# A change to a kernel

A Trainium2 kernel in raw Bass. Each change is traced through the code before it is run; then its result is given, and at the end why.

## The inputs

From the reference program:

~~~python
kernel_name = 'mk_macaron_d2_jaxref_r8_595ff7'
~~~

The reference program's inputs, by name, type and shape:

~~~text
L0_attn_x: float32 [4, 1024, 128]
L0_attn_Wq: float32 [128, 128]
L0_attn_Wk: float32 [128, 128]
L0_attn_Wv: float32 [128, 128]
L0_attn_Wo: float32 [128, 128]
L0_attn_norm_w: float32 [128]
L0_ffn_Wg: float32 [128, 8]
L0_ffn_W1: float32 [8, 128, 256]
L0_ffn_W2: float32 [8, 256, 128]
L1_attn_key_in: float32 [256, 4, 128]
L1_attn_value_in: float32 [256, 4, 128]
L1_attn_ln_g: float32 [128]
L1_attn_ln_b: float32 [128]
L1_attn_Wu: float32 [256, 128]
L1_attn_bu: float32 [256]
L1_attn_Wv: float32 [256, 128]
L1_attn_bv: float32 [256]
L1_attn_Wb: float32 [128, 128]
L1_attn_bb: float32 [128]
L1_attn_qqw: float32 [128]
L1_attn_qqb: float32 [128]
L1_attn_qkw: float32 [128]
L1_attn_qkb: float32 [128]
L1_attn_lqw: float32 [128]
L1_attn_lqb: float32 [128]
L1_attn_lkw: float32 [128]
L1_attn_lkb: float32 [128]
L1_attn_Wo: float32 [128, 256]
L1_attn_bo: float32 [128]
L1_attn_w_rel: float32 [127]
L1_ffn_Wr: float32 [8, 128]
L1_ffn_W1: float32 [8, 128, 512]
L1_ffn_b1: float32 [8, 512]
L1_ffn_W2: float32 [8, 512, 128]
L1_ffn_b2: float32 [8, 128]
~~~

## The kernel

This version passes the check below. Parts that the changes do not touch are left out, as marked.

~~~python
from contextlib import ExitStack
import concourse.bass as bass
from concourse import mybir
F32 = mybir.dt.float32
BF16 = mybir.dt.bfloat16
F16 = mybir.dt.float16
I32 = mybir.dt.int32
ALU = mybir.AluOpType
ACT = mybir.ActivationFunctionType
AX = mybir.AxisListType.X
ds = bass.ds
P = 128
# ... lines 13 to 16 left out
C_STRICT = 256
C_BACK = C_STRICT + 64
# ... lines 19 to 23 left out
def program(nc, d, out):
    B, L, D = d["x"].shape
    T = B * L
# ... lines 27 to 36 left out
    with ctx:
# ... lines 38 to 64 left out
        arena = sb("arena", [P, 11520])
# ... lines 66 to 69 left out
        strict, back = (consts[:, i:i + P // 2].bitcast(BF16) for i in (C_STRICT, C_BACK))
# ... lines 71 to 123 left out
        UNITS = T // P + E
        PAIRS = {k: HALVES[k] * UNITS // 2 for k in HALVES}
        SLOT_TILES = {k: 2 * n for k, n in PAIRS.items()}
        BODY = 8
        YRING = 4
        TOK = 16
# ... lines 130 to 146 left out
        assert UNITS % BODY == 0
        starts = sb("starts", [1, 2, UNITS])
        tcmp = {k: rt[0:1, 2:5, :].rearrange("p a b -> p (a b)")[:, 0:h * UNITS * E]
                .rearrange("p (h t e) -> p h t e", h=h, e=E) for k, h in HALVES.items()}
        tsum = {k: rt[0:1, 5, 0:2 * h * UNITS].rearrange("p (a h t) -> p a h t", a=2, h=h) for k, h in HALVES.items()}
        pair_e = sb("pair_e", [1, 2 * UNITS // BODY], I32)
# ... lines 153 to 183 left out
        def load_w2(sp):
            sp.wait_ge(*ln0.at("turned", NS))
            sp.wait_ge(*moe0.at("xrow", 16 * B))
# ... lines 187 to 367 left out
        def ln_tensor(pe, s, after, early=None):
# ... lines 369 to 392 left out
        def ln_scalar(act, s, after=None, behind=None, early=None):
            def norms(i):
                for g, (a, b) in enumerate(s["groups"]):
# ... lines 396 to 431 left out
                        behind(i)
                return [lambda i=i: rows(i) for i in range(NS)]
            norms(0)
            following = [a // TPS for a, b in s["groups"]] if s["halves"] else []
            for i in range(NS):
                if i + 1 < NS and i + 1 not in following:
                    norms(i + 1)
                evict(i)
                if i + 1 in following:
                    norms(i + 1)
            if after is not None:
                after(NS - 2)
                after(NS - 1)
        warm_sem = sem("table_warm")
        warmed = [0]
        def warm(act, function):
            warmed[0] += 1
            c = warmed[0]
            nc.scalar.activation(eps[:, c:c + 1], eps[:, 0:1], function).then_inc(warm_sem, 1)
        R_P, R_GRID, R_KEPT, R_V, R_W, R_INC, R_A, R_B, R_C, R_D, R_K1 = range(11)
        def v3(i):
            return rt[:, i, :].rearrange("p (t e) -> p t e", e=E)
        def over_e(a):
            return a.unsqueeze(2).to_broadcast([P, NT, E])
        def over_t(a):
            return a.unsqueeze(1).to_broadcast([P, NT, E])
        QUAD = 4
        FLIGHT = 4
        RINGS = dict(xT=2, act=2, low=2, down=4, y=2)
        RING = 2
        SEARCH = 15
        GROUP = NT // B
        ROUND = 12582912.0
        loaded = [sem(f"loaded{b}") for b in range(B)]
        gathered = [sem(f"gathered{k}") for k in range(BODY)]
        ystored = [sem(f"ystored{k}") for k in range(YRING)]
        brought = [sem(f"brought{k}") for k in range(TOK)]
        GATHERED, YSTORED, BROUGHT = ([[0] for i in range(n)] for n in (BODY, YRING, TOK))
        xdram, ydram = {}, {}
        def tiles_of(t):
            return 1 if t % (UNITS // 2) == UNITS // 2 - 1 else 2
        def gathered_by(s, t):
            return gathered[t % BODY], GATHERED[t % BODY][s["index"]] + \
# ... lines 475 to 481 stand in the diff
                mine = [t for t in range(PAIRS[k]) if t % BODY == i]
                GATHERED[i].append(GATHERED[i][-1] + sum(16 * tiles_of(t) for t in mine))
            for i in range(YRING):
                YSTORED[i].append(YSTORED[i][-1] + 16 * len(range(i, PAIRS[k], YRING)))
            for i in range(TOK):
                BROUGHT[i].append(BROUGHT[i][-1] + 16 * len(range(i, k * NT, ring)) * (i < ring))
        xhl = arena[:, 0:4096].bitcast(BF16).rearrange("p (t c) -> p t c", c=2 * P)
        lo_hot = [arena[:, 4096 + 1024 * i:5120 + 1024 * i].bitcast(F16).rearrange("p (c t) -> p c t", t=PART)
                  for i in range(2)]
        hi_hot = arena[:, 6144:6144 + NSLOT * PART // 2].bitcast(F16).rearrange("p (c t) -> p c t", t=PART)
        hi_tok = [arena[:, 6784 + NSLOT * PART // 2 * i:6784 + NSLOT * PART // 2 * (i + 1)].bitcast(F16)
                  .rearrange("p (c t) -> p c t", t=PART) for i in range(2)]
        ysb = arena[:, 4096:4096 + YRING * W].rearrange("p (k j n) -> p k j n", k=YRING, j=2)
        ytok = rt[:, 0:8, :].rearrange("p a (k n) -> p (a k) n", n=P)
        def moe(stage, ln, index, FC, w1, w2, wr, bias, top2, order, lg=None, ahead=4, ring=TOK, back=None, amid=None):
            K, n = (2 if top2 else 1), SLOT_TILES[2 if top2 else 1]
            s = layer_sems("moe", dict(logits=1, exp=1, ptT=2 - K, count=(2 - K) * (SEARCH + 1), thr=2 - K,
                                       prefix=3 - K, placed=3, cols=2 - K, xrow=16 * B, cast=n // 2 * bias,
                                       xhi=(2 - K) * (n // 2), onehot=2 * K,
                                       inv=2 * K, idx=K, half=(K - 1) * NT, turned=n // 2, up=n // 2, gelu=n // 2 * bias, comb=NT,
                                       **{q: RINGS[q] + n // 2 for q in RINGS}))
            s["route"] = sem(f"{stage}_route")
            s.base["route"] = 0
# ... lines 505 to 510 stand in the diff
            def take(words):
                nonlocal o
                o += words
                return turned[:, o - words:o]
            rows = take(2 * BODY * P)
            s["xs"] = rows.rearrange("p (t c) -> p t c", c=P) if K == 1 else \
                rows.bitcast(BF16).rearrange("p (t c) -> p t c", c=2 * P)
            s["hh"], s["hl16"] = (take(2 * FC * W).bitcast(BF16).rearrange("p (k n) -> p k n", k=4) for i in range(2))
            s["h32"] = take(2 * FC * W).rearrange("p (k n) -> p k n", k=2)
            s["xT_t"] = rt[:, 6:8, :].bitcast(BF16)
            return s
        def moe_tensor(pe, s, weights=(), biases=False):
            FC, K, tiles = s["FC"], s["K"], s["tiles"]
            router = bank[6]
            if s["ln"] is not None:
                ln_tensor(pe, s["ln"], ln_logits(pe, s["ln"], s["wr"], K)).then_inc(s["logits"], 1)
            pe.wait_ge(ld["consts"], 16)
            if biases:
                gau_bias(pe)
            if not s["top2"]:
                pe.wait_ge(*s.at("route", s["mark"]["p"]))
                for k in range(2):
                    last = nc.tensor.transpose(bank[7][:, P * k:P * k + P], rt[:, R_P, P * k:P * k + P], ident)
                last.then_inc(s["ptT"], 1)
                for mark in s["mark"]["counts"]:
                    pe.wait_ge(*s.at("route", mark))
                    nc.tensor.matmul(bank[7][:, 256:260], same_expert, count_in, start=True, stop=True)\
                        .then_inc(s["count"], 1)
                pe.wait_ge(*s.at("route", s["mark"]["above"]))
                nc.tensor.matmul(bank[7][:, 256:257], same_expert, count_in[:, 0:1], start=True, stop=True)\
                    .then_inc(s["count"], 1)
                pe.wait_ge(*s.at("route", s["mark"]["goal"]))
                for k in range(2):
                    last = nc.tensor.transpose(bank[7][:, 260 + E * k:260 + E * k + E], thr_in[:, k, :], ident[0:E, 0:E])
                last.then_inc(s["thr"], 1)
                pe.wait_ge(*s.at("route", s["mark"]["ties"]))
                nc.tensor.matmul(router[:, 0:256], back, eqb, start=True, stop=False)
                nc.tensor.matmul(router[:, 0:256], ones_bf[:], inc, start=False, stop=True).then_inc(s["prefix"], 1)
            pe.wait_ge(*s.at("placed", 1))
            nc.tensor.matmul(within(K), strict, all_tiles(K), start=True, stop=True)
            nc.tensor.matmul(total(K), ones_bf[:], all_tiles(K), start=True, stop=True)\
                .then_inc(s["prefix"], 1)
            for q in range(2 * K):
                pe.wait_ge(*s.at("onehot", q + 1))
                for t in range(PART):
                    last = nc.tensor.matmul(by_slot[q // 2], lo_hot[q % 2][:, :, t], hi_tok[q % 2][:, 0:UNITS, t],
# ... lines 557 to 559 left out
            pairs = s["pairs"]
# ... lines 561 to 564 left out
            def packed(c):
                return pe.value_load(pair_e[0:1, ds(c, 1)], min_val=0, max_val=E ** BODY - 1)
            PER = 2
            def expert(packs, k):
                found = []
                for unit in range(PER * k, PER * k + PER):
                    e = (packs[unit // BODY] // E ** (unit % BODY)) % E
                    found.append((pe.snap(e * (FC * P)), pe.snap(e * P) if s["bias"] else None))
                return found
            def turn(t):
                k, js = t % BODY, js_of(t)
                pe.wait_ge(*gathered_by(s, t))
                pe.wait_ge(*s.at("xT", t + 1))
                if K == 1:
                    for j in js:
                        last = nc.tensor.transpose(bank[7 * (k % 2)][:, P * j:P * j + P], s["xs"][:, 2 * (k % BODY) + j], ident)
                else:
                    o = bank[7 * (k % 2)][:].bitcast(BF16)
                    for h in range(2):
                        for j in js:
                            last = nc.tensor.transpose(o[:, W * h + P * j:W * h + P * j + P],
                                                       s["xs"][:, 2 * (k % BODY) + j, P * h:P * h + P], ident_bf[:])
# ... lines 587 to 602 left out
            def down(t, e):
                k, r, js = t % BODY, t % 2, js_of(t)
# ... lines 605 to 620 left out
            def known(t):
                if len(packs) * BODY < PER * (t + 1):
# ... lines 623 to 631 left out
            for t in range(pairs):
                if t + 3 < pairs:
                    turn(t + 3)
                if t + 2 < pairs:
# ... lines 636 to 638 left out
        def moe_scalar(act, s, meanwhile=None, late=()):
            FC = s["FC"]
# ... lines 641 to 669 left out
            if s["bias"]:
                act.wait_ge(ld["consts2"], 64)
                for c in range(2 * s["pairs"] // BODY):
                    pack = act.value_load(pair_e[0:1, ds(c, 1)], min_val=0, max_val=E ** BODY - 1)
                    for k in range(BODY // 2):
                        biased(BODY // 2 * c + k, [act.snap((pack // E ** unit) % E * FC) for unit in (2 * k, 2 * k + 1)])
            else:
                for t in range(s["pairs"]):
                    plain(t, t % 4)
        within, total = (lambda K, i=i: bank[7][:, NMAX - i * E * HALVES[K]:NMAX - (i - 1) * E * HALVES[K]] for i in (2, 1))
        by_slot = bank[7][:, 0:UNITS], bank[5][:, 0:UNITS]
# ... lines 681 to 685 left out
        def moe_credits(dve, s):
            for i, (q, ring) in enumerate(RINGS.items()):
                nc.vector.memset(credit[:, 20 + i:21 + i], 0.0).then_inc(s[q], ring)
            for q, ring in RINGS.items():
                dve.wait_ge(*s.at(q, ring))
        def moe_vector(dve, s, early=None, late=None):
# ... lines 692 to 793 left out
            for h in range(H):
                g = slice(E * h, E * (h + 1))
                done(nc.vector.tensor_scalar(before[:, g], within(K)[:, g], float(P * UNITS * h - 1), None, ALU.add))
# ... lines 797 to 805 left out
            for k, pick in enumerate(picks):
# ... lines 807 to 815 left out
            def tokens(h):
                dve.wait_ge(*s.at("inv", 2 * h + 2))
                nc.vector.tensor_scalar(token[:, UNITS * h:UNITS * (h + 1)], by_slot[h], T / 2, None, ALU.add).then_inc(s["idx"], 1)
            for q in range(2 * K):
# ... lines 820 to 825 left out
                done(nc.vector.tensor_tensor(hi_hot[:, 0:UNITS], iota[:, UNITS * h:UNITS * (h + 1)],
                                             hi.to_broadcast([P, UNITS, PART]), ALU.is_equal))
                done(nc.vector.tensor_tensor(hi_tok[q % 2][:, 0:UNITS], hi_hot[:, 0:UNITS],
                                             token_no[K][:, part].unsqueeze(1).to_broadcast([P, UNITS, PART]), ALU.mult))
# ... lines 830 to 832 left out
            pairs = s["pairs"]
            compared, summed = tcmp[K], tsum[K]
            done(nc.vector.tensor_tensor(compared, starts[:, 1:2].unsqueeze(3).to_broadcast([1, H, UNITS, E]),
                                         end[0:1].rearrange("p (h e) -> p h e", h=H).unsqueeze(2)
                                         .to_broadcast([1, H, UNITS, E]), ALU.is_ge))
            done(nc.vector.tensor_reduce(summed[:, 0], compared, AX, ALU.add))
            done(nc.vector.tensor_scalar(summed[:, 1], summed[:, 0], float(E - 1), None, ALU.min))
            done(nc.vector.tensor_tensor(summed[:, 0], summed[:, 1], starts[:, 0:1].to_broadcast([1, H, UNITS]), ALU.mult))
            packed = summed[:, 1].rearrange("p h t -> p (h t)")[:, 0:H * UNITS // BODY]
            done(nc.vector.tensor_reduce(packed, summed[:, 0].rearrange("p h (c k) -> p (h c) k", k=BODY), AX, ALU.add))
            nc.vector.tensor_copy(pair_e[:, 0:H * UNITS // BODY], packed).then_inc(s["placed"], 2)
# ... lines 844 to 858 left out
            def copy_turned(t):
                k = t % BODY
# ... lines 861 to 875 left out
            def low(t):
                k, r = t % BODY, t % 2
                dve.wait_ge(*s.at("act", t + 1 + RING))
                if s["bias"]:
                    dve.wait_ge(*s.at("cast", t + 1))
                nc.vector.tensor_tensor(s["hl16"][:, k % 4], s["h32"][:, r], s["hh"][:, k % 4], ALU.subtract)\
                    .then_inc(s["low"], 1)
            def finish(t):
                k, turns = t % BODY, t // YRING
                dve.wait_ge(*s.at("down", t + 1 + RINGS["down"]))
                dve.wait_ge(ystored[k % YRING], YSTORED[k % YRING][s["index"]] + 16 * turns)
                nc.vector.tensor_copy(ysb[:, k % YRING], bank[5 + k % 2][:, 0:W].rearrange("p (j n) -> p j n", j=2))\
                    .then_inc(s["y"], 1)
            if early is not None:
                early(dve)
            copy_turned(0)
            copy_turned(1)
            cast(0)
            low(0)
            copy_turned(2)
            for t in range(pairs):
                if t + 1 < pairs:
                    cast(t + 1)
                if t + 3 < pairs:
                    copy_turned(t + 3)
                if t + 1 < pairs:
                    low(t + 1)
                finish(t)
                for i in s["amid"].get(t + 1, ()):
                    combine_one(dve, s, i)
            if late is not None:
                late(dve)
        def result(s, n):
            k, i = n // QUAD % s["K"], n % QUAD
            quad = n // (QUAD * s["K"])
            return s["order"][QUAD * quad + i], k, QUAD * quad + i
        def combine_one(dve, s, n):
            K, ring = s["K"], s["ring"]
            t, k, nth = result(s, n)
            dve.wait_ge(brought[n % ring], BROUGHT[n % ring][s["index"]] + 16 * (n // ring + 1))
            if k:
                dve.wait_ge(*s.at("half", nth + 1))
            at = place(K, t)
            nc.vector.scalar_tensor_tensor(x[:, t, :], ytok[:, n % ring], small[:, 3 + k, at:at + 1], x[:, t, :],
                                           ALU.mult, ALU.add).then_inc(s["comb" if k == K - 1 else "half"], 1)
# ... lines 921 to 926 stand in the diff
                    t, _, nth = result(s, n)
                    dve.wait_ge(*s.at("comb", nth + 1))
                    next_stats([t])
            if K == 2 and next_stats is not None:
                for i in range(QUAD * quad, QUAD * (quad + 1)):
                    dve.wait_ge(*s.at("comb", i + 1))
                    next_stats([s["order"][i]])
        def combine_all(dve, s, next_ln=None, last=None):
            if next_ln is None:
                for n in range(sum(len(a) for a in s["amid"].values()), s["K"] * NT):
                    combine_one(dve, s, n)
                return
            groups = next_ln["groups"]
            halves = ln_halves if next_ln["halves"] else ln_rows
            blocks = lambda g: halves(dve, next_ln, range(groups[g][0] // TPS, groups[g][1] // TPS))
            counted = 0
            def count(tiles):
                nonlocal counted
                ln_stats(next_ln, tiles)
                counted += len(tiles)
            def behind():
                for g, (a, b) in enumerate(groups[:-1]):
                    while counted < b:
                        yield
                    yield from moments_by_steps(dve, next_ln, g)
                    if 1 <= g < len(groups) - (1 if next_ln["rows"] else 2):
                        yield from blocks(g - 1)
            chain = behind()
            for quad in range(NT // QUAD):
                combine(dve, s, quad, count, chain)
            finish_steps(chain)
            lows = iter(()) if next_ln["rows"] else blocks(len(groups) - 3)
            for step, _ in enumerate(moments_by_steps(dve, next_ln, len(groups) - 1)):
                if step % 6 == 5:
                    next(lows, None)
            finish_steps(lows)
            if last is not None:
                last(dve)
            if not next_ln["rows"]:
                for g in (len(groups) - 2, len(groups) - 1):
                    finish_steps(blocks(g))
        def rows_sync(sp, s):
            rows = s["xdram"].rearrange("(t p) c -> p t c", p=P)
# ... lines 970 to 977 left out
        def moe_sync(sp, s):
            for t in range(s["pairs"]):
# ... lines 980 to 982 left out
        def moe_pool(pool, s, meanwhile=None):
# ... lines 984 to 988 left out
            for t in range(s["pairs"]):
                if t % (UNITS // 2) == 0:
                    pool.wait_ge(*s.at("idx", 1 + t // (UNITS // 2)))
                if t >= s["ahead"]:
                    pool.wait_ge(*s.at("turned", t - s["ahead"] + 1))
                for j in range(tiles_of(t)):
                    tile = 2 * t + j
                    nc.gpsimd.indirect_dma_start(
                        out=s["xs"][:, 2 * (t % BODY) + j], out_offset=None, in_=s["xdram"],
                        in_offset=bass.IndirectOffsetOnAxis(ap=token[:, tile:tile + 1], axis=0))\
                        .then_inc(gathered[t % BODY], 16)
                if t in s["amid"]:
                    if t == min(s["amid"]):
                        results_stored(pool, s, UNITS // 2)
                    for n in s["amid"][t]:
                        bring_one(pool, s, n)
            if meanwhile is not None:
                meanwhile(pool)
        def results_stored(pool, s, pairs):
            for r in range(YRING):
                pool.wait_ge(*stored_by(s, r, pairs))
        def bring_one(pool, s, n):
            K, ring, back = s["K"], s["ring"], s["back"]
            t, k, nth = result(s, n)
            if n >= back:
                pool.wait_ge(*s.at("comb" if k == K - 1 else "half", result(s, n - back)[2] + 1))
            at = place(K, t)
            nc.gpsimd.indirect_dma_start(
                out=ytok[:, n % ring], out_offset=None,
                in_=s["ydram"][0:P * UNITS] if K == 2 and at < PART else s["ydram"],
                in_offset=bass.IndirectOffsetOnAxis(ap=slot_i[:, k, at:at + 1], axis=0))\
                .then_inc(brought[n % ring], 16)
        def moe_bring_all(pool, s):
            left = list(range(sum(len(a) for a in s["amid"].values()), s["K"] * NT))
            half = left if not s["amid"] else [n for n in left if n < s["K"] * NT // 2]
            if s["amid"]:
                for n in half:
                    bring_one(pool, s, n)
                left = left[len(half):]
            results_stored(pool, s, s["pairs"])
            for n in left:
                bring_one(pool, s, n)
# ... lines 1031 to 1041 left out
        for i, n in enumerate(("kt", "v", "am", "oT", "sq", "S", "pre")):
# ... lines 1043 to 1100 left out
                    last = nc.tensor.matmul(O[:, 0:P], ga["S"][:, i % 2], ga["qT"][:, tok], start=False, stop=True)
# ... lines 1102 to 1205 left out
        def gla_credits(dve):
            for i, (q, v) in enumerate((("qcopied", 2), ("fused", 1), ("scaled", 4), ("act1", 2), ("am", 2),
# ... lines 1208 to 1326 left out
            for _ in range(4 * TPS):
                next(chain)
            finish_steps(by_turns(rms_by_steps(ready, NT), chain))
            finish_steps(by_turns(moments_by_steps(dve, next_ln, last - 1), updates(last)))
            finish_steps(moments_by_steps(dve, next_ln, last))
        NJ = L // P
        au = sems("gau", "stat", "chain", "scal", "norm", "moved", "turned", "copied", "high", "low", "b", "bs", "uvp", "uv",
                  "qkp", "qkc", "dve", "first", "z", "zt", "ztc", "o", "add", "rb", "sel", "rows")
        l6 = sems("logits6", "stat", "scal", "norm", "turned", "copied", "lg", "lgc", "hl", "xrow0", "xrow1")
        uv = arena[:, 0:4096].rearrange("p (k n f) -> p k n f", k=2, n=B)
        qk = arena[:, 4096:6144].rearrange("p (k n f) -> p k n f", k=2, n=B)
        bs = arena[:, 6144:7168].rearrange("p (k f) -> p k f", k=2)
        z = arena[:, 7168:9216].rearrange("p (k n f) -> p k n f", k=2, n=B)
        zT = arena[:, 9216:10240].rearrange("p (n c f) -> p n c f", n=B, c=2)
        junk = arena[:, 10240:11520].rearrange("p (a f) -> p a f", a=10)
        kern = sb("kern", [P, 4, 10])
        OFF = [0, 1, 3, 6]
        by_step = lambda ap: ap.rearrange("p (n j f) -> p j n f", n=B, f=P)
        x_step = x[:].rearrange("p (n j) f -> p j n f", n=B)
        step_tiles = lambda j: [NJ * n + j for n in range(B)]
        def gau_pool(pool):
            pool.wait_ge(ld["gau"], LD_GAU)
            for n in range(B):
                for i in range(2):
                    nc.gpsimd.tensor_scalar(rotqk[:, n, P * i:P * i + P], rot[:, n, :], cols[:, 3 + i:4 + i], 0.0,
                                            ALU.mult, ALU.add).then_inc(pr["gau"], 1)
                nc.gpsimd.tensor_copy(bias10[:, OFF[n]:OFF[n] + n + 1], wrel[:, 3 - n:4]).then_inc(pr["gau"], 1)
            nc.gpsimd.tensor_copy(wuvh[:], wuv).then_inc(pr["gau"], 1)
            pool.wait_ge(pr["gau"], 13)
            nc.gpsimd.tensor_tensor(wuvl[:], wuv, wuvh[:], ALU.subtract).then_inc(pr["gau"], 1)
        def gau_select(pool):
            nc.gpsimd.memset(rot_sel, 0.0).then_inc(au["sel"], 1)
            pool.wait_ge(au["sel"], 1)
            for i in range(2):
                nc.gpsimd.tensor_copy(rot_sel[:, i].rearrange("p (q f) -> p q f", q=3)[:, :, 0],
                                      cols[:, 5 + i:6 + i].to_broadcast([P, 3])).then_inc(au["sel"], 1)
        def gau_rows(pool):
            n = 0
            def done(ins):
                nonlocal n
                n += 1
                ins.then_inc(au["rows"], 1)
                pool.wait_ge(au["rows"], n)
# ... lines 1370 to 1375 stand in the diff
            done(nc.gpsimd.tensor_copy(rot_hi, rot_f))
            done(nc.gpsimd.tensor_copy(rot_rows[32:64], rot_hi[32:64]))
            done(nc.gpsimd.tensor_tensor(rot_f, rot_f, rot_hi, ALU.subtract))
            done(nc.gpsimd.tensor_copy(rot_rows[64:BR], rot_f[64:BR]))
        GAU_ROWS = 7
        def gau_bias(pe):
            pe.wait_ge(au["sel"], 3)
            for n in range(B):
                for i in range(2):
                    last = nc.tensor.matmul(bank[2 + n // 2][0:BR, 256 * (n % 2) + P * i:256 * (n % 2) + P * i + P],
                                            rot_sel[:, i, :], rot[:, n, :], start=True, stop=True)
            last.then_inc(au["rb"], 1)
        def gau_scalar_bias(act):
            act.wait_ge(au["rb"], 1)
            for i in range(2):
                nc.scalar.activation(rot_f[:, NMAX * i:NMAX * (i + 1)], bank[2 + i][0:BR, :], ACT.Copy).then_inc(au["rb"], 1)
        def rows6_pool(pool, j):
            x6 = xn[:].rearrange("p (n j) f -> p j n f", n=B)[:, j]
            pool.wait_ge(l6["norm"], B * (j + 1))
            if j >= 2:
                pool.wait_ge(l6[f"xrow{j % 2}"], 16 * (j // 2))
            nc.gpsimd.tensor_copy(x6hl[:, j % 2, :, 0:P], x6).then_inc(l6["hl"], 1)
            pool.wait_ge(l6["hl"], 2 * j + 1)
            nc.gpsimd.tensor_tensor(x6hl[:, j % 2, :, P:2 * P], x6, x6hl[:, j % 2, :, 0:P], ALU.subtract)\
                .then_inc(l6["hl"], 1)
        def gau_rows_pool(pool, s):
# ... lines 1402 to 1408 stand in the diff
                rows6_pool(pool, j)
        def rows6_sync(sp, s):
            for j in range(NJ):
                sp.wait_ge(l6["hl"], 2 * j + 2)
                sp.dma_start(s["xdram"].rearrange("(n j p) c -> j p n c", n=B, p=P)[j], x6hl[:, j % 2])\
                    .then_inc(l6[f"xrow{j % 2}"], 16)
        LOOSE = NJ - 2
        turned_bank = lambda j: bank[1] if j > LOOSE else bank[0]
        logits_bank = lambda j: bank[2 + j - LOOSE] if j >= LOOSE else bank[0]
        def gau_tensor(pe, router):
            pe.wait_ge(au["rows"], GAU_ROWS)
            def base(j):
                pe.wait_ge(au["copied"], j + 1)
                pe.wait_ge(au["high"], j + 1)
                nc.tensor.matmul(bank[0][:], wbT[:], by_step(xnT)[:, j], start=True, stop=True).then_inc(au["b"], 1)
            def values(j):
                pe.wait_ge(au["low"], j + 1)
                for n in range(B):
                    at = B * j + n
                    ps = bank[1 + n % 2][:]
                    tok = slice(P * j + L * n, P * j + L * n + P)
                    if at >= 2:
                        pe.wait_ge(au["uv"], at - 1)
                    nc.tensor.matmul(ps, ones_bf[0:BR, 0:P], uvrows[:], start=True, stop=False)
                    nc.tensor.matmul(ps, xh[:, tok], wuvh[:], start=False, stop=False)
                    nc.tensor.matmul(ps, xl[:, tok], wuvh[:], start=False, stop=False)
                    nc.tensor.matmul(ps, xh[:, tok], wuvl[:], start=False, stop=True).then_inc(au["uvp"], 1)
            def turn(j):
                pe.wait_ge(au["norm"], B * (j + 1))
                if j >= 5:
                    pe.wait_ge(l6["lgc"], j - 4)
                elif j >= 1:
                    pe.wait_ge(au["bs"], j)
                for n in range(B):
                    last = nc.tensor.transpose(bank[0][:, P * n:P * n + P], x2n[:, j % 2, n], ident)
                last.then_inc(au["turned"], 1)
            def heads(j):
                pe.wait_ge(au["bs"], j + 1)
                for n in range(B):
                    if n % 2 == 0 and j >= 1:
                        pe.wait_ge(au["qkc"], 2 * (j - 1) + n // 2 + 1)
                    ps = bank[3 + n // 2][:, 256 * (n % 2):256 * (n % 2) + 256]
                    nc.tensor.matmul(ps, ones_bf[0:BR, 0:P], rot_rows[:, 2 * P * n:2 * P * (n + 1)], start=True, stop=False)
# ... lines 1452 to 1464 left out
            def turn6(j):
# ... lines 1466 to 1472 left out
                for n, t in enumerate(step_tiles(j)):
# ... lines 1474 to 1493 left out
            for j in range(NJ + 4):
                new, mixed, moved = j < NJ, 0 <= j - 2 < NJ, 0 <= j - 4
                if new:
                    turn(j)
                if mixed:
                    turn_z(j - 2)
                if new:
                    base(j)
                elif moved:
                    turn6(j - 4)
                if mixed:
                    outputs(j - 2)
                if new:
                    values(j)
                    heads(j)
                if new and moved:
                    turn6(j - 4)
                if moved:
                    logits(j - 4)
        def gau_scalar(act):
            warm(act, ACT.Silu)
            def base(j):
                act.wait_ge(au["b"], j + 1)
                nc.scalar.activation(bs[:, j % 2], bank[0][:], ACT.Silu, bias=cols[:, 2:3]).then_inc(au["bs"], 1)
            def norms(j):
                act.wait_ge(au["scal"], j + 1)
                if j >= 2:
                    act.wait_ge(au["turned"], j - 1)
                for n, t in enumerate(step_tiles(j)):
                    nc.scalar.activation(x2n[:, j % 2, n], x[:, t, :], ACT.Identity, bias=nwt[:, S_NB + 1, t:t + 1],
                                         scale=nwt[:, S_RS + 1, t:t + 1]).then_inc(au["norm"], 1)
            def move(j):
                act.wait_ge(au["norm"], B * (j + 1))
                for n, t in enumerate(step_tiles(j)):
                    nc.scalar.activation(x[:, t, :], x[:, t, :], ACT.Identity, bias=nwt[:, S_NB, t:t + 1],
                                         scale=nwt[:, 0, t:t + 1]).then_inc(au["moved"], 1)
            def values(j, batches):
                if j >= 2:
                    act.wait_ge(au["z"], j - 1)
                for n in batches:
                    act.wait_ge(au["uvp"], B * j + n + 1)
                    nc.scalar.activation(uv[:, j % 2, n], bank[1 + n % 2][:], ACT.Silu).then_inc(au["uv"], 1)
            def turned(j):
                act.wait_ge(au["turned"], j + 1)
                ps = bank[0][:].rearrange("p (n f) -> p n f", n=B)
                for t, q in ((xnT, "copied"), (xh, "high")):
# ... lines 1540 to 1545 stand in the diff
                                         ACT.Copy).then_inc(au["qkc"], 1)
            def first_terms(j):
                if j >= 2:
                    act.wait_ge(au["zt"], 2 * (j - 1))
                act.wait_ge(au["uv"], B * (j + 1))
                act.wait_ge(au["dve"], kernel_known[j])
                for n in (1, 2, 3, 0):
                    nc.scalar.activation(z[:, j % 2, n], uv[:, j % 2, 0, 0:EH], ACT.Copy,
                                         scale=kern[:, 3, OFF[n]:OFF[n] + 1]).then_inc(au["first"], 1)
            def norms6(j):
                act.wait_ge(l6["scal"], j + 1)
                for t in step_tiles(j):
                    nc.scalar.activation(xn[:, t, :], x[:, t, :], ACT.Identity, bias=nwt[:, S_NB, t:t + 1],
                                         scale=nwt[:, S_RS, t:t + 1]).then_inc(l6["norm"], 1)
            def turned_z(j):
                if j >= 1:
                    act.wait_ge(au["o"], j)
                for h in range(2):
                    act.wait_ge(au["zt"], 2 * j + h + 1)
                    nc.scalar.activation(zT[:, 2 * h:2 * h + 2], bank[5 + h][:].rearrange("p (a c f) -> p a c f", a=2, c=2),
                                         ACT.Copy).then_inc(au["ztc"], 1)
            def turned6(j):
                act.wait_ge(l6["turned"], j + 1)
                nc.scalar.activation(x6T[:, j % 2], turned_bank(j)[:], ACT.Identity).then_inc(l6["copied"], 1)
            def logits(j):
                act.wait_ge(l6["lg"], j + 1)
                nc.scalar.activation(lg_row.rearrange("p (h n j e) -> p h n j e", h=2, n=B, e=E)[:, j // HSTEPS, :, j % HSTEPS],
                                     logits_bank(j)[:, 0:B * E].rearrange("p (n e) -> p n e", n=B), ACT.Copy).then_inc(l6["lgc"], 1)
            for j in range(NJ + 4):
                new, mixed, moved = j < NJ, 0 <= j - 2 < NJ, 0 <= j - 4
                if new:
                    if j == 0:
                        norms(0)
                    turned(j)
                if mixed:
                    turned_z(j - 2)
                if new:
                    base(j)
                if 0 <= j - 1 < NJ:
                    first_terms(j - 1)
                if new:
                    move(j)
                    values(j, (0, 1))
                    if j + 1 < NJ:
                        norms(j + 1)
                    values(j, (2, 3))
# ... lines 1592 to 1735 left out
                    half()
                if mixing:
                    dve.wait_ge(au["first"], B * j + 3)
                    mixed(term(1, 3))
                if moving:
                    step(S_RS)
                if mixing:
                    mixed_so_far()
                    term(2, 2)
                if moving:
                    moments_so_far()
                    moved(nc.vector.tensor_tensor(one(S_NB), one(S_NEG), one(S_RS), ALU.mult))
                    if five is not None:
                        moved(nc.vector.tensor_tensor(one(S_NB + 1), one(S_NEG), one(S_RS + 1), ALU.mult))
                        moved(nc.vector.tensor_scalar(one(0), one(S_RS), 1.0, None, ALU.add))
                if mixing:
                    mixed(term(2, 3))
                if moving:
                    moments_so_far()
                    if five is not None:
                        nc.vector.memset(credit[:, 16:17], 0.0).then_inc(au["scal"], 1)
                    if six is not None:
                        nc.vector.memset(credit[:, 17:18], 0.0).then_inc(l6["scal"], 1)
                if mixing:
                    mixed_so_far()
                    mixed(term(3, 3))
                    mixed_so_far()
                    dve.wait_ge(au["first"], B * (j + 1))
                    nc.vector.tensor_tensor(z[:, par], z[:, par], uv[:, par, :, EH:2 * EH], ALU.mult).then_inc(au["z"], 1)
                    dve.wait_ge(au["z"], j + 1)
            for j in range(-3, NJ + 1):
                five = j + 3 if j + 3 < NJ else None
                six = j - 1 if 0 <= j - 1 < NJ else None
                if six is not None:
                    add(six)
                if five is not None:
                    combine(dve, s, five, stats5)
                scales_and_heads(five, six, j + 1)
        W0 = dict(FC=FC0, w1=(w1h0, w1l0), w2=(w2h0, w2l0), wr=wrc[:, 0, :], bias=False, top2=False)
        W1 = dict(FC=FC1, w1=(w1h1, w1l1), w2=(w2h1, w2l1), wr=wrc[:, 1, :], bias=True, top2=True)
        in_order = list(range(NT))
        by_steps = [t for j in range(NJ) for t in step_tiles(j)]
        ln0 = layernorm(x, xn, [GROUP, GROUP, NT - 2 * GROUP], raw=lambda i: (loaded[TPS * i // GROUP], 16))
# ... lines 1779 to 1790 stand in the diff
        @block.sync
        def _(sp):
            load_sync(sp)
            rows_sync(sp, moe0)
            load_w2(sp)
            moe_sync(sp, moe0)
            rows_sync(sp, moe2)
            moe_sync(sp, moe2)
            rows_sync(sp, moe3)
            moe_sync(sp, moe3)
            rows6_sync(sp, moe6)
            moe_sync(sp, moe6)
            HALF_B = GROUP // 2
            for g in range(2 * B):
                sp.wait_ge(*moe6.at("comb", HALF_B * (g + 1)))
                h, b = g // B, g % B
                first = GROUP * b + HALF_B * h
                sp.dma_start(out[b].rearrange("(a p) n -> p a n", p=P)[:, HALF_B * h:HALF_B * (h + 1)],
                             x[:, first:first + HALF_B]).then_inc(stored, 16)
            sp.wait_ge(stored, 16 * 2 * B)
        @block.gpsimd
        def _(pool):
            nc.gpsimd.memset(ones_bf[:], 1.0).then_inc(pr["pool"], 1)
            nc.gpsimd.memset(ones_f[:], 1.0).then_inc(pr["pool"], 1)
            nc.gpsimd.memset(eps[:], 0.5).then_inc(pr["pool"], 1)
            pool.wait_ge(ld["ident"], 16)
            nc.gpsimd.tensor_copy(ident_bf[:], ident).then_inc(pr["pool"], 1)
            pool.wait_ge(pr["w0l"], 2)
            moe_pool(pool, moe0, gau_pool)
            moe_bring_all(pool, moe0)
            gla_pool(pool, rows_pool(pool))
            moe_pool(pool, moe2)
            moe_bring_all(pool, moe2)
            gau_select(pool)
            ln_rows_pool(pool, ln3)
            moe_pool(pool, moe3, gau_rows)
            gau_rows_pool(pool, moe3)
            moe_pool(pool, moe6)
            moe_bring_all(pool, moe6)
        @block.vector
        def _(dve):
            gla_credits(dve)
            moe_credits(dve, moe0)
            norm0_vector(dve, ln0)
            moe_vector(dve, moe0, lambda dve: split_low(dve, 0), lambda dve: split_low(dve, 1))
            moe_credits(dve, moe2)
            dve.wait_ge(pr["gau"], 14)
            gla_prepare(dve)
            combine_all(dve, moe0, ln1, gla_first_products)
            gla_vector(dve, ln2)
            dve.wait_ge(pr["rows"], ROWS_DONE)
            moe_vector(dve, moe2)
            moe_credits(dve, moe3)
            combine_all(dve, moe2, ln3)
            moe_vector(dve, moe3)
            moe_credits(dve, moe6)
            gau_vector(dve, moe3)
            moe_vector(dve, moe6)
            combine_all(dve, moe6)
        @block.scalar
        def _(act):
            act.wait_ge(pr["pool"], 3)
            warm(act, ACT.Identity)
            moe_scalar(act, moe0, split_high, late=ln_scalar(act, ln0, behind=first_high(act)))
# ... lines 1855 to 1857 left out
            moe_scalar(act, moe2, late=ln_scalar(act, ln2))
            ln_scalar(act, ln3)
            gau_scalar_bias(act)
            moe_scalar(act, moe3)
            act.wait_ge(ld["gau"], LD_GAU)
            gau_scalar(act)
            moe_scalar(act, moe6)
        @block.tensor
        def _(pe):
# ... lines 1867 to 1870 left out
            moe_tensor(pe, moe0, [(pr["w0l"], 2)])
            ln_tensor(pe, ln1, gla_queries(pe, ln1), gla_first_keys(pe))
            gla_tensor(pe, ln1)
            moe_tensor(pe, moe2)
# ... lines 1875 to 1877 left out
            moe_tensor(pe, moe3, [(au["rb"], 3)], biases=True)
            gau_tensor(pe, wrc[:, 1, :])
            moe_tensor(pe, moe6)
def kernel(**inputs):
# ... lines 1882 to 1909 left out
    T = a['L0_attn_x'].shape[0] * a['L0_attn_x'].shape[1]
# ... lines 1911 to 1948 left out
~~~

## The check

Each version is built for the chip and then run in the instruction-level simulator with its race detector on. The run must end, and the outputs must be finite and agree with the reference within bounds. A version can fail by a data race, a semaphore race, a deadlock, NaN or inf, wrong values, a read of memory that it has not written, or a refusal by the build. The simulator fills memory that was never written with NaN and refuses most reads of bytes that still belong to an earlier tile.

## Change 1, to the kernel above

~~~diff
--- before.py
+++ after.py
@@ -475,7 +475,7 @@
                 sum(16 * tiles_of(u) for u in range(t % BODY, t + 1, BODY))
         def stored_by(s, r, pairs):
             return ystored[r], YSTORED[r][s["index"]] + 16 * len(range(r, pairs, YRING))
-        for name, k, ring in (("moe0", 1, TOK), ("moe2", 1, TOK), ("moe3", 2, TOK), ("moe6", 2, 2 * QUAD)):
+        for name, k, ring in (("moe0", 1, TOK), ("moe2", 1, TOK), ("moe3", 2, 2 * QUAD), ("moe6", 2, 2 * QUAD)):
             xdram[name] = nc.dram_tensor(f"xrows_{name}", [T, k * P], F32 if k == 1 else BF16, kind="Internal").ap()
             ydram[name] = nc.dram_tensor(f"y_{name}", [SLOT_TILES[k] * P, P], F32, kind="Internal").ap()
             for i in range(BODY):
@@ -505,6 +505,7 @@
             s["lg"] = bank[6][:, 0:256] if lg is None else lg
             s.update(ln=ln, FC=FC, w1=w1, w2=w2, wr=wr, bias=bias, top2=top2, index=index, order=order, K=K, tiles=n)
             s.update(ahead=ahead, ring=ring, back=ring if back is None else back, amid=amid or {})
+            s["done_amid"] = {n for ns in s["amid"].values() for n in ns}
             s["xdram"], s["ydram"] = xdram[stage], ydram[stage]
             s["pairs"] = n // 2
             o = 0
@@ -921,6 +922,8 @@
         def combine(dve, s, quad, next_stats, chain=iter(())):
             K = s["K"]
             for n in range(QUAD * K * quad, QUAD * K * (quad + 1)):
+                if n in s["done_amid"]:
+                    continue
                 combine_one(dve, s, n)
                 if K == 1:
                     some_steps(chain)
@@ -1370,6 +1373,8 @@
             pool.wait_ge(au["rb"], 3)
             for k in range(BODY):
                 pool.wait_ge(gathered[k], GATHERED[k][moe3["index"] + 1])
+            for r in range(2 * QUAD):
+                pool.wait_ge(brought[r], BROUGHT[r][moe3["index"]] + 16 * len(moe3["done_amid"]) // (2 * QUAD))
             done(nc.gpsimd.tensor_copy(rot_hi, rot_f))
             done(nc.gpsimd.tensor_copy(rot_rows[0:32], rot_hi[0:32]))
             done(nc.gpsimd.tensor_tensor(rot_f, rot_f, rot_hi, ALU.subtract))
@@ -1402,7 +1407,8 @@
             results_stored(pool, s, s["pairs"])
             for j in range(NJ):
                 for n in range(2 * QUAD * j, 2 * QUAD * (j + 1)):
-                    bring_one(pool, s, n)
+                    if n not in s["done_amid"]:
+                        bring_one(pool, s, n)
                 if j >= 7:
                     rows6_pool(pool, j - 7)
             for j in range(NJ - 7, NJ):
@@ -1540,6 +1546,8 @@
                     nc.scalar.activation(by_step(t)[:, j], ps, ACT.Identity, bias=cols[:, 1:2], scale=cols[:, 0:1])\
                         .then_inc(au[q], 1)
             def heads(j):
+                if j == 0:
+                    results_stored(act, moe3, moe3["pairs"])
                 for h in range(2):
                     act.wait_ge(au["qkp"], 2 * j + h + 1)
                     nc.scalar.activation(qk[:, j % 2, 2 * h:2 * h + 2], bank[3 + h][:].rearrange("p (a f) -> p a f", a=2),
@@ -1779,12 +1787,14 @@
         by_half = sorted(in_order, key=lambda t: place(2, t))
         AMID = UNITS // 2 + 6
         amid = {t: [2 * (t - AMID), 2 * (t - AMID) + 1] for t in range(AMID, UNITS)}
+        at_pair = [AMID + n * (UNITS - AMID) // (6 * QUAD) for n in range(6 * QUAD)]
+        first_steps = {t: [n for n, a in enumerate(at_pair) if a == t] for t in sorted(set(at_pair))}
         moe0 = moe("moe0", ln0, 0, **W0, order=in_order, back=FLIGHT)
         ln1 = layernorm(x, xn, [8, 8, 8, 4, 4], halves=True)
         ln2 = layernorm(x, xn, [24, 8], raw=lambda i: (gl["add"], TPS * (i + 1)))
         moe2 = moe("moe2", ln2, 1, **W0, order=in_order, back=FLIGHT)
         ln3 = layernorm(x, xn, [8, 8, 8, 8], raw=lambda i: moe2.at("comb", TPS * (i + 1)), halves="rows")
-        moe3 = moe("moe3", ln3, 2, **W1, order=by_steps, back=2 * QUAD)
+        moe3 = moe("moe3", ln3, 2, **W1, order=by_steps, ahead=BODY, ring=2 * QUAD, amid=first_steps)
         moe6 = moe("moe6", None, 3, **W1, order=by_half, lg=lg_row, ahead=BODY, ring=2 * QUAD, amid=amid)
         moe6["ready"] = [(l6["lgc"], NJ)]
         stored = sem("stored")
~~~

### Trace

1. Inventory of the hunks, in order.
 - The `moe3` ring goes from `TOK` (16) to `2 * QUAD` (8), which alters `BROUGHT` and `ytok` slots.
 - `moe()` gains `s["done_amid"]`.
 - `combine` skips results in that set.
 - `gau_rows` (Pool) adds waits on `brought[0..7]`.
 - `gau_rows_pool` skips brings already done.
 - ACT `heads(0)` waits on `ystored` through `results_stored(act, ...)`.
 - `at_pair` and `first_steps` are new, and `moe3` gets `ahead=BODY`, `ring=8`, `amid=first_steps`.

2. Sizes. `bank[6][:, 0:256]` holds NT·E logits; four groups of 8 tiles give NT = 32, E = 8, B = 4, NJ = 8. Then UNITS = 40, `PAIRS[2]` = 40, AMID = 26. `lo_hot` takes 1024 words, or 2048 F16, for 128 × PART, so PART = 16.

3. Ring counts. `16 * len(range(i, 64, 8)) * (i < 8)` is 128 for i < 8 and 0 above. Result n uses slot n % 8 and waits base + 16·(n//8 + 1); n = 63 waits base + 128, the exact total. `moe6` bases are built from the same list. Counts agree.

4. Schedule. `at_pair[n] = 26 + n*14//24`: n = 0,1 → 26; 2,3 → 27; 4,5 → 28; 6 → 29; 7,8 → 30; 9,10 → 31; 11 → 32; 12,13 → 33; 15 → 34; 19,20 → 37; 23 → 39. Keys 26..39 are all at most 39, so both Pool (at pair t) and DVE (after `finish(t-1)`, last `finish(38)`) visit them all. n ascends in both.

5. Do results 0..23 need only the first 20 pairs, the amount that `results_stored(pool, s, UNITS // 2)` covers? They are the tiles 8n+0, 8n+1, 8n+2 of steps 0, 1, 2, with both picks each. `bring_one` reads `s["ydram"][0:P * UNITS]` only when `place(2, t) < PART`. `place` is left out, but `lg_row` is laid out `(h n j e)` and written at `j // HSTEPS`, which puts low steps in half 0. With HSTEPS = NJ/2, at is 4n + j, at most 14. The first half is 5120 rows, 40 tiles, pairs 0..19. The sources are stored: `stored_by` asks for 16·5 per ring slot.

6. Can `ystored[r]` reach that value by other increments? `finish(t)` waits `16 * turns` before overwriting the slot, so the store of pair t+4 is issued only after pair t's full 16. No mixing of two stores in flight.

7. Deadlock through Pool? Bring n ≥ 8 at pair a waits for the combine of n-8. Bring 8 at pair 30 waits `half >= 1`, made after `finish(25)`; DVE by then needs `copy_turned(28)`, whose gather precedes 30. Bring 15 at 34 needs result 7, keyed 30, after `finish(29)`, needing gather 32. Bring 23 at 39 needs result 15, keyed 34, needing gather 36. `results_stored` at pair 26 needs `down(19)`, after `turn(22)`. Margin of two pairs or more each time.

8. `ahead=BODY`. Gather t writes `xs` slots 2·(t%8)+j and waits `turned >= t - 7`, so pair t-8 has been transposed by PE. Gather 8 waits `turned >= 1`. That is the exact release point, and `gathered[t % 8]` never has two pairs open.

9. Do the early brings hit live SBUF? Slots 0..7 are `rt[:, 0:4]`. `xT_t` is `rt[:, 6:8]`, live through pair 39, and disjoint; ring 16 would have collided. `tcmp[2]` is `rt[0:1, 2:5]`, last read before `placed` is raised by 2; Pool at pair 26 has waited for stores that derive from that packing. Within the ring, bring n waits for combine n-8, which reads the slot.

10. Writes to `x` during `moe3`: the combine writes `x[:, t]` after `finish(25)`. The norms of `ln3` read `x` before the rows reach DRAM, and gathers depend on those rows. Reads are ordered ahead.

11. `combine` in `gau_vector`: quads 0..2 skip n = 0..23, then wait `comb >= nth+1`, already satisfied by n = 4..7, 12..15, 20..23. Quad 3 begins at n = 24 with `brought[0]` base + 64. Pool's j = 3 brings wait on results 16..23, complete from `moe_vector`. Every result is brought and combined once.

12. `moe3` steps 0..2 no longer order the attention start behind `results_stored(all)`. What do late stores still read? `ysb` is `arena[4096:5120]`, W = 256. `qk[:, 0]` is the same 1024 words, first written by ACT `heads(0)`. The new `results_stored(act, moe3, 40)` waits 16·10 on each of four semaphores before that write. `uv`, `bs`, `z`, `zT` and `junk` are outside `ysb`. Exposure closed by that line.

13. Other `moe3` buffers: DVE reaches `gau_vector` only after `finish(39)`, which waits for PE's last `down`. ACT norms wait `au["scal"]`, PE's queue holds `moe_tensor` first. The Trainium skill's PSUM page makes same-bank overlap an error, yet the last bank 5/6 reads precede DVE's later signals.

14. A lost order: the combine of step 0 formerly followed Pool's `gau_rows`, because the brings came after it. Now DVE's statistics and ACT's `norms(0)` may run while `gau_rows` still reads `rot_f` and `rot_hi`. PE waits `au["rows"] >= GAU_ROWS`, so everything behind a transpose (`bs`, `uv`, `qk`, `z`) is guarded. What remains is `x2n` from ACT and DVE's scratch, perhaps `junk` at `arena[10240:11520]`. The allocations of `rot_f`, `rot_hi` and `x2n` are left out, so no overlap can be shown.

15. `gau_rows` added wait: base + 16·24//8 = base + 48 for each of 8 slots, exactly the three brings per slot. All were issued earlier on Pool, and each ends without any later Pool instruction. No hang.

16. Forecast. Counts, ring slots, halves and progress close. The riskiest new access is ACT's early `qk` write over `ysb`, closed by `results_stored(act, moe3, moe3["pairs"])`. The residual risk is a race between `gau_rows` and an early ACT or DVE write in an unprinted placement. A pass is expected, with a data race as the main alternative.

Verdict before the run: it passes the check (chance of passing: 70 in 100).

### Result

The version passed the check. It also gave the right result on a Trainium2 chip.

## Why change 1 passed

A near version failed with a data race:

~~~text
RaceCondition: Single-core race (core 0)
WRITE(arena) without proper synchronization with prior op READ(arena) that updates ystored0 to 320, but this WRITE only waited on ystored0 >= 304. The prior op is SDMA packets on HWDGE queue of SP (qSPDynamicHW) engines 0,1,2,3,4,5,6,7,8,9,10,11,12,13,14,15 (#130 on engine 0).
Prior Instruction I-273 :  SP DMACopy wait:S[moe_y]>=83 out=[dt.float32@y_moe3_set+1179648:[[128, 128], [16384, 2], [1, 128]]] in=[dt.float32@arena_set+4096:[[11520, 128], [128, 2], [1, 128]]] queue=qSPDynamicHW mode=Copy oob_is_err=True cce_op=AluOpType.bypass single_packet=False ant_dge_precooked=True  update:S[ystored0]+=16
[cut]
~~~

From that version to this one:

~~~diff
--- before.py
+++ after.py
@@ -1547,4 +1547,6 @@
                         .then_inc(au[q], 1)
             def heads(j):
+                if j == 0:
+                    results_stored(act, moe3, moe3["pairs"])
                 for h in range(2):
                     act.wait_ge(au["qkp"], 2 * j + h + 1)
~~~

The weakest place is `arena[4096:5120]`. `ysb` holds four result slots there, and `qk[:, 0]` is the same 1024 words. In the kernel before the change, Pool's `results_stored(pool, s, s["pairs"])` stood ahead of every `moe3` bring, so it also stood ahead of the combines and of the step-0 norms, transposes and heads that follow them. Now `amid=first_steps` lets `moe_vector` combine results 0 to 23, and that chain no longer reaches `heads(0)`.

The near version lacks only `results_stored(act, moe3, moe3["pairs"])`. Its message names the store of pair 36 (output offset 1179648 = 36 · 32768), which reads `arena` from 4096 and raises `ystored0` to 320. The WRITE was ordered only after 304, the value `finish(36)` waits for: 160 from `moe0` and `moe2`, plus 16 · 9. The cut message does not name the writer; it is likely ACT's `qk` copy. The added line waits for 160 + 16 · 10 = 320, and likewise on the other three slots, before that copy.

The deciding rule comes from the message and the code: an engine's write must be ordered after the completion of the DMA reading those bytes, here by a wait for its full count. The Trainium skill's DMA page agrees that only the full increment shows a DMA complete.

The trace in hindsight. The forecast was right. Step 12 decided it: it found `qk[:, 0]` over `ysb`, saw that the early combines removed the old order, and closed the place with the wait that the near version lacks. Recounted, `at_pair`, 128 per `brought` slot, base + 64 for result 24 and base + 48 in `gau_rows` all hold.

Step 5 rested on the left-out `place` and on a guess of `HSTEPS`; step 10 gave "Reads are ordered ahead" without a closing line; step 14 rested on the left-out placement of `rot_f`, `rot_hi` and `x2n`. The clean run clears those doubts for the checker, and the correct chip result shows no harm in that run, though it does not prove every order.

To carry over. When part of a result-gathering stage moves earlier, list what its old full-stage wait protected indirectly. For each buffer that the next stage overlays, check that its first writer is still ordered after the completion of every DMA read of it, for example by a wait for the full semaphore count, its own or one relayed from another engine.
